# A change to a kernel

A Trainium2 kernel in raw Bass. Each change is traced through the code before it is run; then its result is given, and at the end why.

## The inputs

From the reference program:

~~~python
kernel_name = 'mk_decoder_postln_d1_seqx_r4_422b66'
~~~

The reference program's inputs, by name, type and shape:

~~~text
x: float32 [16, 128, 1024]
ctx_4096: float32 [16, 128, 1024]
L0_attn_W_in: float32 [4096, 1024]
L0_attn_conv_w: float32 [2048, 4]
L0_attn_conv_b: float32 [2048]
L0_attn_W_x: float32 [96, 2048]
L0_attn_W_dt: float32 [2048, 64]
L0_attn_b_dt: float32 [2048]
L0_attn_A_log: float32 [2048, 16]
L0_attn_D: float32 [2048]
L0_attn_W_out: float32 [1024, 2048]
L0_xattn_Wq: float32 [512, 128]
L0_xattn_Wk: float32 [512, 128]
L0_xattn_Wv: float32 [512, 128]
L0_xattn_Wo: float32 [128, 512]
L0_xattn_bo: float32 [128]
L0_xattn_g: float32 [1, 128, 1]
L0_ffn_router_w: float32 [4, 1024]
L0_ffn_A: float32 [4, 16, 1024]
L0_ffn_B: float32 [4, 1024, 16]
~~~

## The kernel

This version passes the check below. Parts that the changes do not touch are left out, as marked.

~~~python
from contextlib import ExitStack
import numpy as np
import concourse.bass as bass
from concourse import mybir
ALU = mybir.AluOpType
ACT = mybir.ActivationFunctionType
F32 = mybir.dt.float32
AX_X = mybir.AxisListType.X
LN_EXP_SET = "natural_log_exp_and_others"
SILU_SET = "silu_and_others"
P = 128
BATCH, SEQ, H = 16, 128, 1024
TOK = BATCH * SEQ
D_IN, N, R = 2048, 16, 64
DT = D_IN // P
KC = H // P
GB = 4
GT = GB * SEQ
NG = TOK // GT
QD = 4
NQ = DT // QD
TT = TOK // P
SS = R + 2 * N
HEADS, DH = 8, 64
HID = HEADS * DH
OT = HID // P
NT = H // P
NE, ER = 4, 16
RA = NE + NE * ER
SLOTS = NT + 3
KEY_SLOTS = (3, 5, 7, 9)
HALF = 512
LN_EPS, RMS_EPS = 1e-5, 1e-6
GATE_STEPS = 12
X_MM, CONV, SS_ADD = 8, 8, 4
T_DONE, SCAN, ACCD, R_ADD, FIN1, FIN, Z_MM, BM = 13, 2, 2, 2, 2, 5, 2, 13
ONE = 1
SEMS = """const_loaded xt_loaded0 xt_loaded1 xt_loaded2 xt_loaded3 pool_const rows_set bdt_loaded a_exp a_neg x_mm conv_base conv_tap conv_done u_done
# ... lines 39 to 42 left out
ln_ok x1_stored
p2_const ph_mm ph_ok gs_ok cn_loaded ct_loaded x1_loaded xres_loaded out_stored
k_mm k_max k_neg k_exp et_mm et_ok g_mm g_ok rk1 rk2 mt_mm mt_ok
q_mm q_max q_sub q_exp q_sum q_rec q_norm qt_mm qs_ok out_mm ob_ok sq_ok
ssq_mm ssq_max ssq_pow dg_ok bc_mm y2a y2_ok l2_stats l2_aggr l2_eps l2_rstd x2_ok x2t_mm x2t_ok
ra_mm gate_step lg_neg gate_exp mg_ok mgt_mm mgt_ok delta_mm x3_add x3_ok""".split()
def program(nc, a, out):
    u_d = nc.dram_tensor("u_scratch", (DT, P, TOK), F32, kind="Internal").ap()
    b_d = nc.dram_tensor("b_scratch", (N, TOK), F32, kind="Internal").ap()
    x1_d = nc.dram_tensor("x1_scratch", (NG + 1, GB, P, H), F32, kind="Internal").ap()
    with ExitStack() as ctx:
        def sb(name, shape):
            return ctx.enter_context(nc.sbuf_tensor(name, shape, F32))
        S = {name: ctx.enter_context(nc.semaphore(name)) for name in SEMS}
        arena = sb("arena", [P, 43008])
        def at(off, *dims):
            v = arena[:, off:off + int(np.prod(dims))]
            if len(dims) == 1:
                return v
            names = "abcd"[:len(dims)]
            return v.rearrange("p (%s) -> p %s" % (" ".join(names), " ".join(names)),
                               **dict(zip(names[1:], dims[1:])))
# ... lines 65 to 90 left out
        mt = at(12800, OT, P)
        qe = at(13312, NT, HID)
        qs = at(17408, OT, H)
        ob = at(21504, H)
        sq = at(22528, H)
        dg = at(23552, NT, P)
        x2 = at(24576, H)
        x2T = at(25600, KC, P)
        mg = at(26624, P)
        mgT = at(26752, P)
        x3 = at(26880, H)
# ... lines 102 to 106 left out
        rat = at(32000, KC, RA)
        bful = at(32544, H)
# ... lines 109 to 116 left out
        ident = sb("ident", [P, P])
        ones = sb("ones", [P, P])
        mhalf = sb("mhalf", [P, 3 * TT])
# ... lines 120 to 123 left out
        bov = sb("bov", [P, 2])
        gs = sb("gs", [P, 1])
# ... lines 126 to 129 left out
        qm = sb("qm", [P, 2, HEADS])
        qz = sb("qz", [P, 2, HEADS])
        qr = sb("qr", [P, 2, HEADS])
        rn = sb("rn", [P, NT])
        lg = sb("lg", [P, NE])
        nlm = sb("nlm", [P, 1])
        lex = sb("lex", [P, NE])
# ... lines 137 to 143 left out
        banks = [ctx.enter_context(nc.psum_tensor(f"banks{i}", [P, 2 * HALF], F32)) for i in range(4)]
        def bank(i):
            return banks[i // 2][:, (i % 2) * HALF:(i % 2 + 1) * HALF]
        def following(g, q):
            return (g, q + 1) if q < NQ - 1 else (g + 1, 0)
        def by_seq(ap):
            return ap.rearrange("p (b t) -> p b t", b=GB)
# ... lines 151 to 155 left out
        def sync_tile(sp, mp, par):
            m = 2 * mp + par
            sp.wait_ge(S["x_mm"], 4 * m - 4 + X_MM)
            sp.wait_ge(S["conv_done"], 4 * m - 4 + CONV)
            sp.dma_start(wxc[par], a["WinX"][bass.ds(m, 1)].rearrange("a p k -> (a p) k"))\
                .then_inc(S[f"wx_loaded{par}"], 16)
        def sync_store_u(sp, mp, par):
            m = 2 * mp + par
            sp.wait_ge(S["u_done"], 4 * m + 4)
            sp.dma_start(u_d[bass.ds(m, 1)].rearrange("a p t -> (a p) t"), ust[par])\
                .then_inc(S[f"u_stored{par}"], 16)
# ... lines 167 to 174 left out
            def gate_weights(i):
                sp.wait_ge(S["z_mm"], 4 * s + i - 1 + Z_MM)
                sp.dma_start(wz[i % 2], a["WinZ"][QD * q + i]).then_inc(S[f"wz_loaded{i % 2}"], 16)
# ... lines 178 to 196 left out
        def sync_store(sp, b):
            sp.wait_ge(S["x3_ok"], b + 1)
            sp.dma_start(out[bass.ds(b, 1)].rearrange("a p h -> (a p) h"), x3)\
                .then_inc(S["out_stored"], 16)
        def sync_context(sp, b):
            sp.wait_ge(S["k_mm"], 4 * b)
            sp.dma_start(cn, a["ctx"][bass.ds(b, 1)].rearrange("a p n -> (a p) n"))\
                .then_inc(S["cn_loaded"], 16)
# ... lines 205 to 217 left out
        def pe_dt(pe, g, q, i):
            d = QD * q + i
            nc.tensor.matmul(bank(4 + i % 2), wdt[:, d * P:(d + 1) * P], tsb[:, bass.ds(g * GT, GT)],
                             start=True, stop=True).then_inc(S["dt_mm"], 1)
# ... lines 222 to 233 left out
        def pe_step(pe, g, q, last=False):
# ... lines 235 to 237 left out
            for n in range(N):
                U = N * s + n
# ... lines 240 to 288 left out
        def pe_keys(pe, b, o):
            if o == 0:
                pe.wait_ge(S["cn_loaded"], 16 * b + 16)
            else:
                pe.wait_ge(S["k_exp"], 4 * b + o)
            for h in range(2):
                last = nc.tensor.matmul(bank(2 + h), wk[:, o * P:(o + 1) * P],
                                        cn[:, h * HALF:(h + 1) * HALF], start=True, stop=True)
            last.then_inc(S["k_mm"], 1)
        def pe_keys_turn(pe, b, t):
            if t == 0:
                pe.wait_ge(S["k_exp"], 4 * b + 4)
                pe.wait_ge(S["qs_ok"], 8 * b)
            elif t == 1:
                pe.wait_ge(S["mt_ok"], b)
            else:
                pe.wait_ge(S["et_ok"], 8 * b + t - 1)
            dst = bank(4 + 2 * (t % 2))
            for o in range(OT):
                last = nc.tensor.transpose(dst[:, o * P:(o + 1) * P], ek[:, o, t * P:(t + 1) * P],
                                           ident[:, :])
            last.then_inc(S["et_mm"], 1)
        def pe_context(pe, b, ts):
            if ts[0] == 0:
                pe.wait_ge(S["ct_loaded"], 16 * b + 16)
                pe.wait_ge(S["et_ok"], 8 * b + 8)
            for t in ts:
                last = nc.tensor.matmul(bank(6), cT[:, t, :], ekT[:, t, :], start=(t == 0),
                                        stop=(t == NT - 1))
            if ts[-1] == NT - 1:
                last.then_inc(S["g_mm"], 1)
        def pe_values(pe, b):
            pe.wait_ge(S["g_ok"], b + 1)
            for h in range(HEADS):
                rows = slice(DH * (h % 2), DH * (h % 2 + 1))
                last = nc.tensor.matmul(bank(6)[rows, (h // 2) * P:(h // 2 + 1) * P],
                                        gT[:, h * DH:(h + 1) * DH], ph[:, h, :], start=True, stop=True)
            last.then_inc(S["mt_mm"], 1)
        def pe_query(pe, b, t):
            if t == 0:
                pe.wait_ge(S["x1_loaded"], 16 * b + 16)
            pe.wait_ge(S["q_sub"], 8 * b + max(t - 1, 0))
            nc.tensor.matmul(bank(t % 2), x1[:, t * P:(t + 1) * P], wq, start=True, stop=True)\
                .then_inc(S["q_mm"], 1)
        def pe_query_turn(pe, b, r):
            pe.wait_ge(S["q_norm"], 8 * b + r + 1)
            if r == 0:
                pe.wait_ge(S["et_ok"], 8 * b + 7)
            else:
                pe.wait_ge(S["qs_ok"], 8 * b + r)
            for o in range(OT):
                last = nc.tensor.transpose(bank(4)[:, o * P:(o + 1) * P], qe[:, r, o * P:(o + 1) * P],
                                           ident[:, :])
            last.then_inc(S["qt_mm"], 1)
        def pe_sequence(pe, b, keys, tail):
            for t in range(SLOTS):
                if t < NT:
                    pe_query(pe, b, t)
                if t < 4:
                    pe_keys_turn(pe, b, 2 * t)
                    pe_keys_turn(pe, b, 2 * t + 1)
                if tail and t in PE_TAIL:
                    PE_TAIL[t](pe, b - 1)
                if keys and t in KEY_SLOTS:
                    pe_keys(pe, b + 1, KEY_SLOTS.index(t))
                if 4 <= t < 8:
                    pe_context(pe, b, (2 * t - 8, 2 * t - 7))
                if t >= 3:
# ... lines 357 to 359 left out
        def pe_attend(pe, b, h):
            if h == 0:
                pe.wait_ge(S["mt_ok"], b + 1)
                pe.wait_ge(S["qs_ok"], 8 * b + 8)
                pe.wait_ge(S["x3_add"], 2 * b + ONE)
            else:
                pe.wait_ge(S["sq_ok"], 2 * b + 1)
            for o in range(OT):
                last = nc.tensor.matmul(bank(5), mt[:, o, :], qs[:, o, h * HALF:(h + 1) * HALF],
                                        start=(o == 0), stop=(o == OT - 1))
            last.then_inc(S["out_mm"], 1)
        def pe_squares(pe, b):
            pe.wait_ge(S["sq_ok"], 2 * b + 2)
            pe.wait_ge(S["mgt_ok"], b + ONE)
            for t in range(NT):
                last = nc.tensor.matmul(bank(7)[:, t:t + 1], sq[:, t * P:(t + 1) * P], ones[:, 0:1],
                                        start=True, stop=True)
            last.then_inc(S["ssq_mm"], 1)
        def pe_norm(pe, b, h):
            if h == 0:
                pe.wait_ge(S["dg_ok"], b + 1 + ONE)
                pe.wait_ge(S["sq_ok"], 2 * b + 2)
            else:
                pe.wait_ge(S["y2a"], 2 * b + 1)
            nc.tensor.matmul(bank(5), ones[:, :], dg[:, 4 * h:4 * h + 4, :].rearrange("p a c -> p (a c)"),
                             start=True, stop=True).then_inc(S["bc_mm"], 1)
        def pe_x2_turn(pe, b, h):
            if h == 0:
                pe.wait_ge(S["x2_ok"], b + 1)
                pe.wait_ge(S["y2a"], 2 * b + 2)
            else:
                pe.wait_ge(S["x2t_ok"], 2 * b + 1)
            for k in range(4):
                last = nc.tensor.transpose(bank(5)[:, k * P:(k + 1) * P],
                                           x2[:, h * HALF + k * P:h * HALF + (k + 1) * P], ident[:, :])
            last.then_inc(S["x2t_mm"], 1)
        def pe_router(pe, b):
            pe.wait_ge(S["x2t_ok"], 2 * b + 2)
            for k in range(KC):
                last = nc.tensor.matmul(bank(7)[:, P:P + RA], x2T[:, k, :], rat[:, k, :], start=(k == 0),
                                        stop=(k == KC - 1))
            last.then_inc(S["ra_mm"], 1)
        def pe_gated(pe, b):
            pe.wait_ge(S["mg_ok"], b + 1)
            nc.tensor.transpose(bank(7)[:, 2 * P:3 * P], mg, ident[:, :]).then_inc(S["mgt_mm"], 1)
        def pe_experts(pe, b, h):
            if h == 0:
                pe.wait_ge(S["mgt_ok"], b + 1 + ONE)
                pe.wait_ge(S["x2t_ok"], 2 * b + 2)
            else:
                pe.wait_ge(S["x3_add"], 2 * b + 1 + ONE)
            nc.tensor.matmul(bank(5), mgT, bful[:, h * HALF:(h + 1) * HALF], start=True, stop=True)\
                .then_inc(S["delta_mm"], 1)
        PE_TAIL = {
            0: lambda pe, b: pe_attend(pe, b, 0),
            1: lambda pe, b: (pe_attend(pe, b, 1), pe_squares(pe, b)),
            2: lambda pe, b: pe_norm(pe, b, 0),
            3: lambda pe, b: pe_norm(pe, b, 1),
            5: lambda pe, b: pe_x2_turn(pe, b, 0),
            6: lambda pe, b: pe_x2_turn(pe, b, 1),
            7: pe_router,
            8: pe_gated,
            9: lambda pe, b: pe_experts(pe, b, 0),
            10: lambda pe, b: pe_experts(pe, b, 1),
        }
        def act_softplus(act, g, q, tiles):
            s = NQ * g + q
            if tiles[0] == 0:
                act.wait_ge(S["dtu_ok"], s + ONE)
            for i in tiles:
                d = dt[q % 2][:, i, :]
                act.wait_ge(S["dt_mm"], 4 * s + i + 1)
                nc.scalar.activation(d, bank(4 + i % 2), ACT.Abs).then_inc(S["dt_abs"], 1)
                act.wait_ge(S["dt_abs"], 4 * s + i + 1)
                nc.scalar.activation(d, d, ACT.Exp, scale=-1.0).then_inc(S["dt_exp"], 1)
                act.wait_ge(S["dt_exp"], 4 * s + i + 1)
                nc.scalar.activation(d, d, ACT.Ln, bias=1.0).then_inc(S["dt_ln"], 1)
        def act_step(act, g, q, last=False):
            s = NQ * g + q
# ... lines 439 to 459 left out
        def act_keys(act, b, o):
            act.wait_ge(S["k_neg"], 4 * b + o + 1)
            if o == 0:
                act.wait_ge(S["et_mm"], 8 * b)
                act.wait_ge(S["rk1"], b)
            nc.scalar.activation(ek[:, o, :], banks[1][:, :], ACT.Exp, bias=nkm[:, o:o + 1],
                                 accum_out=ksum[:, o:o + 1]).then_inc(S["k_exp"], 1)
        def act_sequence(act, b, keys, tail):
            for t in range(SLOTS):
# ... lines 469 to 482 left out
                if t >= 3:
                    r = t - 3
                    act.wait_ge(S["qt_mm"], 8 * b + r + 1)
                    if r == 0:
                        act.wait_ge(S["out_mm"], 2 * b)
                    nc.scalar.activation(qs[:, :, r * P:(r + 1) * P],
                                         bank(4).rearrange("p (o n) -> p o n", o=OT), ACT.Copy)\
                        .then_inc(S["qs_ok"], 1)
                if t == 7:
                    act.wait_ge(S["g_mm"], b + 1)
                    act.wait_ge(S["mt_mm"], b)
                    nc.scalar.activation(gT, bank(6), ACT.Copy).then_inc(S["g_ok"], 1)
        def act_attended(act, b, h):
            half = slice(h * HALF, (h + 1) * HALF)
            act.wait_ge(S["out_mm"], 2 * b + h + 1)
            if h == 0:
                act.wait_ge(S["y2_ok"], b)
                act.wait_ge(S["ssq_mm"], b)
            nc.scalar.activation(ob[:, half], bank(5), ACT.Identity, bias=bov[:, 0:1])\
                .then_inc(S["ob_ok"], 1)
            nc.scalar.activation(sq[:, half], bank(5), ACT.Square, bias=bov[:, 0:1]).then_inc(S["sq_ok"], 1)
        def act_x2_turned(act, b, h):
            act.wait_ge(S["x2t_mm"], 2 * b + h + 1)
            if h == 0:
                act.wait_ge(S["ra_mm"], b)
            nc.scalar.activation(x2T[:, 4 * h:4 * h + 4, :], bank(5).rearrange("p (k t) -> p k t", k=4),
                                 ACT.Copy).then_inc(S["x2t_ok"], 1)
        def act_gate(act, b):
            act.wait_ge(S["lg_neg"], b + 1)
            nc.scalar.activation(lex[:, :], lg[:, :], ACT.Exp, bias=nlm[:, :]).then_inc(S["gate_exp"], 1)
        def act_gated_turned(act, b):
            act.wait_ge(S["mgt_mm"], b + 1)
            nc.scalar.activation(mgT, bank(7)[:, 2 * P:3 * P], ACT.Copy).then_inc(S["mgt_ok"], 1)
        ACT_TAIL = {
            0: lambda act, b: act_attended(act, b, 0),
            1: lambda act, b: act_attended(act, b, 1),
            5: lambda act, b: act_x2_turned(act, b, 0),
            6: lambda act, b: act_x2_turned(act, b, 1),
            7: act_gate,
            8: act_gated_turned,
        }
        def pool_rstd(pool, g):
            pool.wait_ge(S["ln_eps"], g + 1)
            nc.gpsimd.tensor_tensor(ve1[:, :], ve1[:, :], mhalf[:, 0:GB], ALU.pow).then_inc(S["ln_rstd"], 1)
        def pool_sequence(pool, b, tail):
            for t in range(NT):
                if tail and t == 2:
                    pool_norm(pool, b - 1)
                pool.wait_ge(S["q_rec"], 8 * b + t + 1)
                v = qe[:, t, :].rearrange("p (h d) -> p h d", h=HEADS)
                nc.gpsimd.tensor_tensor(v, v, qr[:, t % 2, :][:, :, None].broadcast_to([P, HEADS, DH]),
                                        ALU.mult).then_inc(S["q_norm"], 1)
                if tail and t == 3:
                    pool_rstd2(pool, b - 1, 0)
            if tail:
                pool_rstd2(pool, b - 1, 1)
        def pool_norm(pool, b):
            pool.wait_ge(S["ssq_max"], b + 1)
            nc.gpsimd.tensor_tensor(rn[:, :], rn[:, :], mhalf[:, 0:NT], ALU.pow).then_inc(S["ssq_pow"], 1)
            pool.wait_ge(S["ssq_pow"], b + 1)
            pool.wait_ge(S["bc_mm"], 2 * b + ONE)
            nc.gpsimd.tensor_tensor(dg, ident[:, :][:, None, :].broadcast_to([P, NT, P]),
                                    rn[:, :][:, :, None].broadcast_to([P, NT, P]), ALU.mult)\
                .then_inc(S["dg_ok"], 1)
        def pool_rstd2(pool, b, k):
            pool.wait_ge(S["l2_eps"], 2 * b + k + 1)
            nc.gpsimd.tensor_tensor(ve1[:, 0:1], ve1[:, 0:1], mhalf[:, 0:1], ALU.pow)\
                .then_inc(S["l2_rstd"], 1)
        def dve_dt(dve, g, q, tiles):
            s = NQ * g + q
            for i in tiles:
                d = dt[q % 2][:, i, :]
                dve.wait_ge(S["dt_ln"], 4 * s + i + 1)
                nc.vector.scalar_tensor_tensor(d, bank(4 + i % 2), 0.0, d, ALU.max, ALU.add)\
                    .then_inc(S["dt_ok"], 1)
        def dve_scan(dve, g, q, n, i):
            U = N * (NQ * g + q) + n
            if i == 0:
                dve.wait_ge(S["bm_ok"], U + 1 + BM)
            dve.wait_ge(S["exp_ok"], 4 * U + i + 1)
            h = hb[n % 4][:, i * GT:(i + 1) * GT]
            nc.vector.tensor_tensor_scan(h, bank(i % 2), h, 0.0, ALU.mult, ALU.add)\
                .then_inc(S["scan_ok"], 1)
# ... lines 566 to 580 left out
        def dve_out(dve, s, c):
            v = rbuf[:, c // 2, (c % 2) * HALF:(c % 2 + 1) * HALF]
            dve.wait_ge(S["o_mm"], 8 * s + c + 1 + ONE)
            dve.wait_ge(S["r_added"], 8 * s + R_ADD)
            nc.vector.tensor_tensor(v, bank(6 + c % 2), v, ALU.add).then_inc(S["r_added"], 1)
# ... lines 586 to 599 left out
        def dve_ln_apply(dve, g):
            dve.wait_ge(S["ln_rstd"], g + 1)
            for t in range(GB):
                nc.vector.tensor_scalar(rbuf[:, t, :], rbuf[:, t, :], mv1[:, t, 0:1], ve1[:, t:t + 1],
                                        ALU.subtract, ALU.mult).then_inc(S["ln_ok"], 1)
        def dve_group(dve, g, last):
            dve.wait_ge(S["acc_ok"], 64 * 4 * g + ACCD)
            nc.vector.tensor_copy(cg[:, :, :], cbt[:, bass.ds(GB * g, GB), :]).then_inc(S["cg_ok"], 1)
            for q in range(NQ):
                dve_step(dve, g, q, last and q == NQ - 1)
# ... lines 610 to 633 left out
            def skip(i):
                dve.wait_ge(S["yt_mm"], 4 * s + i + 1 + ONE)
                nc.vector.scalar_tensor_tensor(yq[:, i, :], uq[q % 2][:, i, :],
                                               dsk[:, QD * q + i:QD * q + i + 1], bank(4 + i % 2),
                                               ALU.mult, ALU.add).then_inc(S["fin1"], 1)
# ... lines 639 to 645 left out
        def dve_keys(dve, b, o):
            dve.wait_ge(S["k_mm"], 4 * b + o + 1)
            nc.vector.tensor_reduce(km[:, o:o + 1], banks[1][:, :], AX_X, ALU.max).then_inc(S["k_max"], 1)
            dve.wait_ge(S["k_max"], 4 * b + o + 1)
            if o == 0:
                dve.wait_ge(S["k_exp"], 4 * b)
            nc.vector.tensor_scalar(nkm[:, o:o + 1], km[:, o:o + 1], -1.0, None, ALU.mult)\
                .then_inc(S["k_neg"], 1)
        def dve_keys_scale(dve, b):
            dve.wait_ge(S["k_exp"], 4 * b + 4)
            nc.vector.reciprocal(rk[:, :], ksum[:, :]).then_inc(S["rk1"], 1)
            dve.wait_ge(S["rk1"], b + 1)
            nc.vector.tensor_scalar(rk[:, :], rk[:, :], DH ** -0.5, None, ALU.mult).then_inc(S["rk2"], 1)
# ... lines 659 to 665 left out
        def dve_sequence(dve, b, keys, tail):
            def start(t):
                ps = bank(t % 2).rearrange("p (h d) -> p h d", h=HEADS)
                dve.wait_ge(S["q_mm"], 8 * b + t + 1)
                nc.vector.tensor_reduce(qm[:, t % 2, :], ps, AX_X, ALU.max).then_inc(S["q_max"], 1)
                dve.wait_ge(S["q_max"], 8 * b + t + 1)
                if tail:
                    dve.wait_ge(S["qt_mm"], 8 * b - 7 + t)
                nc.vector.tensor_tensor(qe[:, t, :].rearrange("p (h d) -> p h d", h=HEADS), ps,
                                        qm[:, t % 2, :][:, :, None].broadcast_to([P, HEADS, DH]),
                                        ALU.subtract).then_inc(S["q_sub"], 1)
            def denominator(t):
                dve.wait_ge(S["q_exp"], 8 * b + t + 1)
                nc.vector.tensor_reduce(qz[:, t % 2, :], qe[:, t, :].rearrange("p (h d) -> p h d", h=HEADS),
                                        AX_X, ALU.add).then_inc(S["q_sum"], 1)
                dve.wait_ge(S["q_sum"], 8 * b + t + 1)
                if t >= 2:
                    dve.wait_ge(S["q_norm"], 8 * b + t - 1)
                nc.vector.reciprocal(qr[:, t % 2, :], qz[:, t % 2, :]).then_inc(S["q_rec"], 1)
            for t in range(SLOTS):
                if t < NT:
                    start(t)
                if 1 <= t <= NT:
                    denominator(t - 1)
                if t == 8:
                    dve_values(dve, b)
                if tail and t in DVE_TAIL:
                    DVE_TAIL[t](dve, b - 1)
                if t == 2:
                    dve_keys_scale(dve, b)
                if keys and t in KEY_SLOTS:
                    dve_keys(dve, b + 1, KEY_SLOTS.index(t))
        def dve_squares(dve, b):
            dve.wait_ge(S["ssq_mm"], b + 1)
            dve.wait_ge(S["dg_ok"], b + ONE)
            nc.vector.tensor_scalar(rn[:, :], bank(7)[:, 0:NT], 1e-24, None, ALU.max)\
                .then_inc(S["ssq_max"], 1)
        def dve_norm_stats(dve, b, k, src):
            for h in range(2):
                nc.vector.bn_stats(st1[:, 0, h, :], src[:, h * HALF:(h + 1) * HALF])\
                    .then_inc(S["l2_stats"], 1)
            dve.wait_ge(S["l2_stats"], 4 * b + 2 * k + 2)
            nc.vector.memset(idle[:, :], 0.0)
            nc.vector.bn_aggr(mv1[:, 0, :], st1[:, 0, :, :].rearrange("p a s -> p (a s)"))\
                .then_inc(S["l2_aggr"], 1)
            dve.wait_ge(S["l2_aggr"], 2 * b + k + 1)
            nc.vector.tensor_scalar(ve1[:, 0:1], mv1[:, 0, 1:2], LN_EPS, None, ALU.add)\
                .then_inc(S["l2_eps"], 1)
        def dve_norm_apply(dve, b, k, src, dst, done):
            dve.wait_ge(S["l2_rstd"], 2 * b + k + 1)
            nc.vector.tensor_scalar(dst, src, mv1[:, 0, 0:1], ve1[:, 0:1], ALU.subtract, ALU.mult)\
                .then_inc(S[done], 1)
        def dve_scaled(dve, b, h):
            half = slice(h * HALF, (h + 1) * HALF)
            dve.wait_ge(S["bc_mm"], 2 * b + h + 1 + ONE)
            dve.wait_ge(S["ob_ok"], 2 * b + 2)
            dve.wait_ge(S["gs_ok"], 1)
            nc.vector.scalar_tensor_tensor(ob[:, half], ob[:, half], gs[:, 0:1], bank(5), ALU.mult,
                                           ALU.mult).then_inc(S["y2a"], 1)
        def dve_second_sum(dve, b):
            dve.wait_ge(S["y2a"], 2 * b + 2)
            dve.wait_ge(S["xres_loaded"], 16 * b + 16)
            dve.wait_ge(S["x3_add"], 2 * b + ONE)
            nc.vector.tensor_tensor(x2, ob, xres, ALU.add).then_inc(S["y2_ok"], 1)
            dve.wait_ge(S["y2_ok"], b + 1)
            dve_norm_stats(dve, b, 0, x2)
        def dve_second_norm(dve, b):
            dve_norm_apply(dve, b, 0, x2, x2, "x2_ok")
        def dve_gates(dve, b):
            step = [0]
            def small(ins):
                step[0] += 1
                ins.then_inc(S["gate_step"], 1)
                dve.wait_ge(S["gate_step"], GATE_STEPS * b + step[0])
            ra = bank(7)[:, P:P + RA]
            of_j = lg[:, :][:, None, :].broadcast_to([P, NE, NE])
            of_e = lg[:, :][:, :, None].broadcast_to([P, NE, NE])
            dve.wait_ge(S["ra_mm"], b + 1)
            small(nc.vector.tensor_copy(lg[:, :], ra[:, 0:NE]))
            small(nc.vector.tensor_reduce(nlm[:, :], lg[:, :], AX_X, ALU.max))
            nc.vector.tensor_scalar(nlm[:, :], nlm[:, :], -1.0, None, ALU.mult).then_inc(S["lg_neg"], 1)
            small(nc.vector.tensor_tensor(cgt[:, :, :], of_j, of_e, ALU.is_gt))
            small(nc.vector.tensor_tensor(cge[:, :, :], of_j, of_e, ALU.is_ge))
# ... lines 749 to 759 left out
                                    gate[:, :][:, :, None].broadcast_to([P, NE, ER]), ALU.mult)\
                .then_inc(S["mg_ok"], 1)
            assert step[0] == GATE_STEPS
        def dve_third_sum(dve, b, h):
            half = slice(h * HALF, (h + 1) * HALF)
            dve.wait_ge(S["delta_mm"], 2 * b + h + 1)
            if h == 0:
                dve.wait_ge(S["out_stored"], 16 * b + ONE)
            nc.vector.tensor_tensor(x3[:, half], bank(5), x2[:, half], ALU.add).then_inc(S["x3_add"], 1)
            if h == 1:
                dve.wait_ge(S["x3_add"], 2 * b + 2 + ONE)
                dve_norm_stats(dve, b, 1, x3)
                dve_norm_apply(dve, b, 1, x3, x3, "x3_ok")
        DVE_TAIL = {
            2: dve_squares,
            3: lambda dve, b: dve_scaled(dve, b, 0),
            4: lambda dve, b: (dve_scaled(dve, b, 1), dve_second_sum(dve, b)),
            5: dve_second_norm,
            7: dve_gates,
            9: lambda dve, b: dve_third_sum(dve, b, 0),
            10: lambda dve, b: dve_third_sum(dve, b, 1),
        }
        block = ctx.enter_context(nc.Block())
        @block.sync
        def _(sp):
            for name in ("out_stored", "u_stored0", "u_stored1"):
                sp.sem_inc(S[name], ONE)
            for i in range(NG):
                sp.dma_start(xT[:, :, i * GT:(i + 1) * GT], a["xT"][:, :, i * GT:(i + 1) * GT])\
                    .then_inc(S[f"xt_loaded{i}"], 16)
                if i == 0:
                    sync_tile(sp, 0, 0)
                    for dst, name in consts0:
                        sp.dma_start(dst, a[name]).then_inc(S["const_loaded"], 16)
            sync_tile(sp, 0, 1)
            sp.wait_ge(S["rows_set"], 1)
            sp.dma_start(wdt[96:97, :], a["b_dt"]).then_inc(S["bdt_loaded"], 16)
            with nc.sync.Fori(1, DT // 2) as mp:
                for par in range(2):
                    sync_tile(sp, mp, par)
                    sync_store_u(sp, mp - 1, par)
            for par in range(2):
                sync_store_u(sp, DT // 2 - 1, par)
            sp.wait_ge(S["bt_rows"], TT // 4)
            sp.dma_start(b_d[:, :], tsb[R:R + N, :]).then_inc(S["b_stored"], 16)
            sp.wait_ge(S["b_stored"], 16)
            sp.wait_ge(S["u_stored0"], 8 * 16 + ONE)
            sp.wait_ge(S["u_stored1"], 8 * 16 + ONE)
            sp.wait_ge(S["phase0_c"], 1)
            sp.wait_ge(S["bt_mm"], TT // 4)
            with nc.sync.Fori(0, NG) as g:
                for q in range(NQ):
                    sync_step(sp, g, q)
            sp.wait_ge(S["o_mm"], 8 * NG * NQ + ONE)
            sp.dma_start(wo, a["WoutT"][NQ - 1]).then_inc(S["wo_loaded"], 16)
            sp.wait_ge(S["ln_ok"], GB * (NG + 1))
            sp.dma_start(x1_d[NG].rearrange("b p h -> p b h"), rbuf[:, :, :]).then_inc(S["x1_stored"], 16)
            sp.wait_ge(S["x1_stored"], 16 * (NG + 1))
            sp.wait_ge(S["o_mm"], 8 * (NG * NQ + 1) + ONE)
            for dst, name in consts2:
                sp.dma_start(dst, a[name]).then_inc(S["p2_const"], 16)
            sync_context(sp, 0)
            for b in range(2):
                sync_seq(sp, b)
            with nc.sync.Fori(2, BATCH - 1) as b:
                sync_seq(sp, b, store=b - 2)
            sync_seq(sp, BATCH - 1, store=BATCH - 3, context=False)
            sync_store(sp, BATCH - 2)
            sync_store(sp, BATCH - 1)
            sp.wait_ge(S["out_stored"], 16 * BATCH + ONE)
        @block.tensor
        def _(pe):
            pe.sem_inc(S["x_mm"], X_MM)
            for name in ("ss_mm", "o_mm", "yt_mm", "bc_mm"):
                pe.sem_inc(S[name], ONE)
            pe.sem_inc(S["t_done"], T_DONE)
            pe.sem_inc(S["z_mm"], Z_MM)
            def through_wx(mp, par):
                m = 2 * mp + par
                for j in range(4):
                    pe.wait_ge(S["u_done"], 4 * m + j + 1)
                    pe.wait_ge(S["ss_added"], 4 * m + j + 1)
                    for i in range(4):
                        t = 4 * j + i
                        last = nc.tensor.matmul(bank(4 + j)[:, i * SS:(i + 1) * SS],
                                                ust[par][:, t * P:(t + 1) * P],
                                                wxT[:, bass.ds(m, 1), :].rearrange("p a s -> p (a s)"),
                                                start=True, stop=True)
                    last.then_inc(S["ss_mm"], 1)
            pe.wait_ge(S["const_loaded"], C0)
            with nc.tensor.Fori(0, DT // 2) as mp:
# ... lines 851 to 903 left out
                PE_TAIL[t](pe, BATCH - 1)
        @block.scalar
        def _(act):
            for name in ("mgt_ok",):
                act.sem_inc(S[name], ONE)
            act.wait_ge(S["const_loaded"], C0)
            act.preload_act_table_set(LN_EXP_SET)
            nc.scalar.activation(a_sb[:, :, :], a_sb[:, :, :], ACT.Exp).then_inc(S["a_exp"], 1)
            act.preload_act_table_set(SILU_SET)
            with nc.scalar.Fori(0, DT // 2) as mp:
                for x in range(8):
                    par, tg = divmod(x, 4)
                    m = 2 * mp + par
                    count = 8 * mp + x + 1
                    act.wait_ge(S["x_mm"], count + X_MM)
                    nc.scalar.activation(cv[x % 2], bank(tg), ACT.Identity, bias=wxc[par][:, H + 4:H + 5],
                                         scale=wxc[par][:, H + 3:H + 4])\
                        .then_inc(S["conv_base"], 1)
                    if tg == 0:
                        act.wait_ge(S[f"u_stored{par}"], 16 * mp + ONE)
                        act.wait_ge(S["ss_mm"], 8 * mp + ONE)
                    act.wait_ge(S["conv_done"], count + CONV)
                    nc.scalar.activation(ust[par][:, tg * GT:(tg + 1) * GT], cv[x % 2], ACT.Silu)\
                        .then_inc(S["u_done"], 1)
            act.preload_act_table_set(LN_EXP_SET)
            act.wait_ge(S["da_zero"], 1)
            act.wait_ge(S["a_neg"], 1)
            act_softplus(act, 0, 0, range(QD))
            with nc.scalar.Fori(0, NG - 1) as g:
                for q in range(NQ):
                    act_step(act, g, q)
            for q in range(NQ):
                act_step(act, NG - 1, q, last=(q == NQ - 1))
            act.wait_ge(S["p2_const"], C2)
            for o in range(OT):
                act_keys(act, 0, o)
            act_sequence(act, 0, keys=True, tail=False)
            with nc.scalar.Fori(1, BATCH - 1) as b:
                act_sequence(act, b, keys=True, tail=True)
            act_sequence(act, BATCH - 1, keys=False, tail=True)
            for t in sorted(ACT_TAIL):
                ACT_TAIL[t](act, BATCH - 1)
        @block.gpsimd
        def _(pool):
            pool.sem_inc(S["bm_ok"], BM)
            for name in ("dtu_ok", "dg_ok"):
                pool.sem_inc(S[name], ONE)
            nc.gpsimd.memset(ident[:, :], 0.0)
            nc.gpsimd.memset(ones[:, :], 1.0)
            nc.gpsimd.memset(mhalf[:, :], -0.5)
            nc.gpsimd.memset(rbuf[:, :, :], 0.0)
            nc.gpsimd.memset(upper[:, :, :], 0.0)
            nc.gpsimd.memset(lower[:, :, :], 0.0).then_inc(S["phase0_zero"], 1)
            pool.wait_ge(S["phase0_zero"], 1)
            for e in range(NE):
                if e < NE - 1:
                    nc.gpsimd.memset(upper[:, e, e + 1:NE], 1.0)
                if e > 0:
                    nc.gpsimd.memset(lower[:, e, 0:e], 1.0)
            nc.gpsimd.affine_select(out=ident[:, :], in_=ident[:, :], compare_op=ALU.not_equal, fill=1.0,
                                    base=0, pattern=[[-1, P]], channel_multiplier=1)\
                .then_inc(S["pool_const"], 1)
            pool.wait_ge(S["ss_mean"], 2)
            flat3 = ss3[:, :, :].rearrange("p a t -> p (a t)")
            nc.gpsimd.tensor_tensor(flat3, flat3, mhalf[:, :], ALU.pow).then_inc(S["ss_rstd"], 1)
            nc.gpsimd.memset(yq, 0.0).then_inc(S["phase0_zero"], 1)
            with nc.gpsimd.Fori(0, NG) as g:
                for q in range(NQ):
                    s = NQ * g + q
                    pool.wait_ge(S["dt_ok"], 4 * s + 4)
                    pool.wait_ge(S[f"u_loaded{q % 2}"], 16 * (2 * g + q // 2 + 1))
                    pool.wait_ge(S["bm_ok"], N * s + BM)
                    nc.gpsimd.tensor_tensor(dtu, dt[q % 2], uq[q % 2], ALU.mult).then_inc(S["dtu_ok"], 1)
                    pool.wait_ge(S["dtu_ok"], s + 1 + ONE)
                    for n in range(N):
                        if q == 0 and n % 4 == 0:
                            pool.wait_ge(S[f"brep_loaded{n // 4}"], 16 * g + 16)
                        pool.wait_ge(S["t_done"], 4 * (N * s + n) - 12 + T_DONE)
                        nc.gpsimd.tensor_tensor(
                            hb[n % 4].rearrange("p (i t) -> p i t", i=QD), dtu,
                            brep[:, n:n + 1, :].broadcast_to([P, QD, GT]), ALU.mult)\
                            .then_inc(S["bm_ok"], 1)
                        if q == 1 and n == 4:
                            pool_rstd(pool, g)
            pool_rstd(pool, NG)
            pool.wait_ge(S["o_mm"], 8 * (NG * NQ + 1) + ONE)
            pool_sequence(pool, 0, tail=False)
            with nc.gpsimd.Fori(1, BATCH) as b:
                pool_sequence(pool, b, tail=True)
            pool_norm(pool, BATCH - 1)
            pool_rstd2(pool, BATCH - 1, 0)
            pool_rstd2(pool, BATCH - 1, 1)
        @block.vector
        def _(dve):
# ... lines 998 to 1078 left out
            dve.wait_ge(S["p2_const"], C2)
            nc.vector.memset(bful[NE * ER:P, :], 0.0).then_inc(S["rows_set"], 1)
            nc.vector.memset(mg[:, NE * ER:P], 0.0).then_inc(S["rows_set"], 1)
            dve.wait_ge(S["ph_mm"], 1)
            nc.vector.tensor_copy(ph, banks[0][:, :].rearrange("p (h c) -> p h c", h=HEADS))\
                .then_inc(S["ph_ok"], 1)
            nc.vector.tensor_scalar(gs[:, :], bov[:, 1:2], float(np.sqrt(SEQ)), None, ALU.mult)\
                .then_inc(S["gs_ok"], 1)
            for o in range(OT):
                dve_keys(dve, 0, o)
            dve_sequence(dve, 0, keys=True, tail=False)
            with nc.vector.Fori(1, BATCH - 1) as b:
# ... lines 1091 to 1129 left out
def kernel(**inputs):
# ... lines 1131 to 1134 left out
    aps = {k[3:]: nc.dram_tensor(k, v.shape, mybir.dt.from_np(v.dtype), kind="ExternalInput").ap()
           for k, v in arrays.items()}
    out = nc.dram_tensor("out", (BATCH, SEQ, H), F32, kind="ExternalOutput").ap()
# ... lines 1138 to 1141 left out
~~~

## The check

Each version is built for the chip and then run in the instruction-level simulator with its race detector on. The run must end, and the outputs must be finite and agree with the reference within bounds. A version can fail by a data race, a semaphore race, a deadlock, NaN or inf, wrong values, a read of memory that it has not written, or a refusal by the build. The simulator fills memory that was never written with NaN and refuses most reads of bytes that still belong to an earlier tile.

## Change 1, to the kernel above

~~~diff
--- before.py
+++ after.py
@@ -43,8 +43,8 @@
 ln_ok x1_stored
 p2_const ph_mm ph_ok gs_ok cn_loaded ct_loaded x1_loaded xres_loaded out_stored
 k_mm k_max k_neg k_exp et_mm et_ok g_mm g_ok rk1 rk2 mt_mm mt_ok
-q_mm q_max q_sub q_exp q_sum q_rec q_norm qt_mm qs_ok out_mm ob_ok sq_ok
-ssq_mm ssq_max ssq_pow dg_ok bc_mm y2a y2_ok l2_stats l2_aggr l2_eps l2_rstd x2_ok x2t_mm x2t_ok
+q_mm q_max q_sub q_exp q_sum q_rec q_norm qt_mm qs_ok out_mm sq_ok
+ssq_mm ssq_ln rnorm_ok y2a y2_ok l2_stats l2_aggr l2_eps l2_rstd x2_ok x2t_mm x2t_ok
 ra_mm gate_step lg_neg gate_exp mg_ok mgt_mm mgt_ok delta_mm x3_add x3_ok""".split()
 def program(nc, a, out):
     u_d = nc.dram_tensor("u_scratch", (DT, P, TOK), F32, kind="Internal").ap()
@@ -93,7 +93,7 @@
         qs = at(17408, OT, H)
         ob = at(21504, H)
         sq = at(22528, H)
-        dg = at(23552, NT, P)
+        rnorm = at(23552, H)
         x2 = at(24576, H)
         x2T = at(25600, KC, P)
         mg = at(26624, P)
@@ -130,7 +130,7 @@
         qm = sb("qm", [P, 2, HEADS])
         qz = sb("qz", [P, 2, HEADS])
         qr = sb("qr", [P, 2, HEADS])
-        rn = sb("rn", [P, NT])
+        gb = sb("gb", [P, 1])
         lg = sb("lg", [P, NE])
         nlm = sb("nlm", [P, 1])
         lex = sb("lex", [P, NE])
@@ -344,13 +344,13 @@
             for t in range(SLOTS):
                 if t < NT:
                     pe_query(pe, b, t)
+                if keys and t in KEY_SLOTS:
+                    pe_keys(pe, b + 1, KEY_SLOTS.index(t))
                 if t < 4:
                     pe_keys_turn(pe, b, 2 * t)
                     pe_keys_turn(pe, b, 2 * t + 1)
                 if tail and t in PE_TAIL:
                     PE_TAIL[t](pe, b - 1)
-                if keys and t in KEY_SLOTS:
-                    pe_keys(pe, b + 1, KEY_SLOTS.index(t))
                 if 4 <= t < 8:
                     pe_context(pe, b, (2 * t - 8, 2 * t - 7))
                 if t >= 3:
@@ -361,66 +361,45 @@
             if h == 0:
                 pe.wait_ge(S["mt_ok"], b + 1)
                 pe.wait_ge(S["qs_ok"], 8 * b + 8)
-                pe.wait_ge(S["x3_add"], 2 * b + ONE)
-            else:
-                pe.wait_ge(S["sq_ok"], 2 * b + 1)
+            pe.wait_ge(S["x3_add"], 2 * b + ONE)
             for o in range(OT):
-                last = nc.tensor.matmul(bank(5), mt[:, o, :], qs[:, o, h * HALF:(h + 1) * HALF],
+                last = nc.tensor.matmul(bank(5 + 2 * h), mt[:, o, :], qs[:, o, h * HALF:(h + 1) * HALF],
                                         start=(o == 0), stop=(o == OT - 1))
             last.then_inc(S["out_mm"], 1)
-        def pe_squares(pe, b):
-            pe.wait_ge(S["sq_ok"], 2 * b + 2)
-            pe.wait_ge(S["mgt_ok"], b + ONE)
-            for t in range(NT):
-                last = nc.tensor.matmul(bank(7)[:, t:t + 1], sq[:, t * P:(t + 1) * P], ones[:, 0:1],
-                                        start=True, stop=True)
-            last.then_inc(S["ssq_mm"], 1)
-        def pe_norm(pe, b, h):
-            if h == 0:
-                pe.wait_ge(S["dg_ok"], b + 1 + ONE)
-                pe.wait_ge(S["sq_ok"], 2 * b + 2)
-            else:
-                pe.wait_ge(S["y2a"], 2 * b + 1)
-            nc.tensor.matmul(bank(5), ones[:, :], dg[:, 4 * h:4 * h + 4, :].rearrange("p a c -> p (a c)"),
-                             start=True, stop=True).then_inc(S["bc_mm"], 1)
-        def pe_x2_turn(pe, b, h):
-            if h == 0:
-                pe.wait_ge(S["x2_ok"], b + 1)
-                pe.wait_ge(S["y2a"], 2 * b + 2)
-            else:
-                pe.wait_ge(S["x2t_ok"], 2 * b + 1)
-            for k in range(4):
-                last = nc.tensor.transpose(bank(5)[:, k * P:(k + 1) * P],
-                                           x2[:, h * HALF + k * P:h * HALF + (k + 1) * P], ident[:, :])
-            last.then_inc(S["x2t_mm"], 1)
+        def pe_squares(pe, b, h):
+            pe.wait_ge(S["sq_ok"], 2 * b + h + 1)
+            nc.tensor.matmul(bank(5 + 2 * h), ones[:, :], sq[:, h * HALF:(h + 1) * HALF],
+                             start=True, stop=True).then_inc(S["ssq_mm"], 1)
+        def pe_x2_turn(pe, b):
+            pe.wait_ge(S["x2_ok"], b + 1)
+            pe.wait_ge(S["ssq_ln"], 2 * b + 2)
+            for k in range(KC):
+                last = nc.tensor.transpose(bank(5 + 2 * (k // 4))[:, k % 4 * P:(k % 4 + 1) * P],
+                                           x2[:, k * P:(k + 1) * P], ident[:, :])
+                if k % 4 == 3:
+                    last.then_inc(S["x2t_mm"], 1)
         def pe_router(pe, b):
             pe.wait_ge(S["x2t_ok"], 2 * b + 2)
             for k in range(KC):
-                last = nc.tensor.matmul(bank(7)[:, P:P + RA], x2T[:, k, :], rat[:, k, :], start=(k == 0),
+                last = nc.tensor.matmul(bank(5)[:, 0:RA], x2T[:, k, :], rat[:, k, :], start=(k == 0),
                                         stop=(k == KC - 1))
             last.then_inc(S["ra_mm"], 1)
         def pe_gated(pe, b):
             pe.wait_ge(S["mg_ok"], b + 1)
-            nc.tensor.transpose(bank(7)[:, 2 * P:3 * P], mg, ident[:, :]).then_inc(S["mgt_mm"], 1)
-        def pe_experts(pe, b, h):
-            if h == 0:
-                pe.wait_ge(S["mgt_ok"], b + 1 + ONE)
-                pe.wait_ge(S["x2t_ok"], 2 * b + 2)
-            else:
-                pe.wait_ge(S["x3_add"], 2 * b + 1 + ONE)
-            nc.tensor.matmul(bank(5), mgT, bful[:, h * HALF:(h + 1) * HALF], start=True, stop=True)\
-                .then_inc(S["delta_mm"], 1)
+            nc.tensor.transpose(bank(7)[:, 0:P], mg, ident[:, :]).then_inc(S["mgt_mm"], 1)
+        def pe_experts(pe, b):
+            pe.wait_ge(S["mgt_ok"], b + 1)
+            for h in range(2):
+                nc.tensor.matmul(bank(5 + 2 * h), mgT, bful[:, h * HALF:(h + 1) * HALF], start=True,
+                                 stop=True).then_inc(S["delta_mm"], 1)
         PE_TAIL = {
             0: lambda pe, b: pe_attend(pe, b, 0),
-            1: lambda pe, b: (pe_attend(pe, b, 1), pe_squares(pe, b)),
-            2: lambda pe, b: pe_norm(pe, b, 0),
-            3: lambda pe, b: pe_norm(pe, b, 1),
-            5: lambda pe, b: pe_x2_turn(pe, b, 0),
-            6: lambda pe, b: pe_x2_turn(pe, b, 1),
-            7: pe_router,
-            8: pe_gated,
-            9: lambda pe, b: pe_experts(pe, b, 0),
-            10: lambda pe, b: pe_experts(pe, b, 1),
+            1: lambda pe, b: pe_attend(pe, b, 1),
+            2: lambda pe, b: (pe_squares(pe, b, 0), pe_squares(pe, b, 1)),
+            5: pe_x2_turn,
+            6: pe_router,
+            7: pe_gated,
+            8: pe_experts,
         }
         def act_softplus(act, g, q, tiles):
             s = NQ * g + q
@@ -496,38 +475,47 @@
             half = slice(h * HALF, (h + 1) * HALF)
             act.wait_ge(S["out_mm"], 2 * b + h + 1)
             if h == 0:
+                act.wait_ge(S["gs_ok"], 2)
                 act.wait_ge(S["y2_ok"], b)
-                act.wait_ge(S["ssq_mm"], b)
-            nc.scalar.activation(ob[:, half], bank(5), ACT.Identity, bias=bov[:, 0:1])\
-                .then_inc(S["ob_ok"], 1)
-            nc.scalar.activation(sq[:, half], bank(5), ACT.Square, bias=bov[:, 0:1]).then_inc(S["sq_ok"], 1)
-        def act_x2_turned(act, b, h):
-            act.wait_ge(S["x2t_mm"], 2 * b + h + 1)
-            if h == 0:
-                act.wait_ge(S["ra_mm"], b)
-            nc.scalar.activation(x2T[:, 4 * h:4 * h + 4, :], bank(5).rearrange("p (k t) -> p k t", k=4),
-                                 ACT.Copy).then_inc(S["x2t_ok"], 1)
+                act.wait_ge(S["ssq_mm"], 2 * b)
+            nc.scalar.activation(sq[:, half], bank(5 + 2 * h), ACT.Square, bias=bov[:, 0:1])
+            nc.scalar.activation(ob[:, half], bank(5 + 2 * h), ACT.Identity, bias=gb[:, 0:1],
+                                 scale=gs[:, 0:1]).then_inc(S["sq_ok"], 1)
+        def act_norm(act, b):
+            act.wait_ge(S["y2a"], b)
+            for h in range(2):
+                act.wait_ge(S["ssq_mm"], 2 * b + h + 1)
+                nc.scalar.activation(rnorm[:, h * HALF:(h + 1) * HALF], bank(5 + 2 * h), ACT.Ln)\
+                    .then_inc(S["ssq_ln"], 1)
+            act.wait_ge(S["ssq_ln"], 2 * b + 2)
+            nc.scalar.activation(rnorm, rnorm, ACT.Exp, scale=-0.5).then_inc(S["rnorm_ok"], 1)
+        def act_x2_turned(act, b):
+            for h in range(2):
+                act.wait_ge(S["x2t_mm"], 2 * b + h + 1)
+                if h == 0:
+                    act.wait_ge(S["ra_mm"], b)
+                nc.scalar.activation(x2T[:, 4 * h:4 * h + 4, :],
+                                     bank(5 + 2 * h).rearrange("p (k t) -> p k t", k=4), ACT.Copy)\
+                    .then_inc(S["x2t_ok"], 1)
         def act_gate(act, b):
             act.wait_ge(S["lg_neg"], b + 1)
             nc.scalar.activation(lex[:, :], lg[:, :], ACT.Exp, bias=nlm[:, :]).then_inc(S["gate_exp"], 1)
         def act_gated_turned(act, b):
             act.wait_ge(S["mgt_mm"], b + 1)
-            nc.scalar.activation(mgT, bank(7)[:, 2 * P:3 * P], ACT.Copy).then_inc(S["mgt_ok"], 1)
+            nc.scalar.activation(mgT, bank(7)[:, 0:P], ACT.Copy).then_inc(S["mgt_ok"], 1)
         ACT_TAIL = {
             0: lambda act, b: act_attended(act, b, 0),
             1: lambda act, b: act_attended(act, b, 1),
-            5: lambda act, b: act_x2_turned(act, b, 0),
-            6: lambda act, b: act_x2_turned(act, b, 1),
-            7: act_gate,
-            8: act_gated_turned,
+            2: act_norm,
+            5: act_x2_turned,
+            6: act_gate,
+            7: act_gated_turned,
         }
         def pool_rstd(pool, g):
             pool.wait_ge(S["ln_eps"], g + 1)
             nc.gpsimd.tensor_tensor(ve1[:, :], ve1[:, :], mhalf[:, 0:GB], ALU.pow).then_inc(S["ln_rstd"], 1)
         def pool_sequence(pool, b, tail):
             for t in range(NT):
-                if tail and t == 2:
-                    pool_norm(pool, b - 1)
                 pool.wait_ge(S["q_rec"], 8 * b + t + 1)
                 v = qe[:, t, :].rearrange("p (h d) -> p h d", h=HEADS)
                 nc.gpsimd.tensor_tensor(v, v, qr[:, t % 2, :][:, :, None].broadcast_to([P, HEADS, DH]),
@@ -536,14 +524,6 @@
                     pool_rstd2(pool, b - 1, 0)
             if tail:
                 pool_rstd2(pool, b - 1, 1)
-        def pool_norm(pool, b):
-            pool.wait_ge(S["ssq_max"], b + 1)
-            nc.gpsimd.tensor_tensor(rn[:, :], rn[:, :], mhalf[:, 0:NT], ALU.pow).then_inc(S["ssq_pow"], 1)
-            pool.wait_ge(S["ssq_pow"], b + 1)
-            pool.wait_ge(S["bc_mm"], 2 * b + ONE)
-            nc.gpsimd.tensor_tensor(dg, ident[:, :][:, None, :].broadcast_to([P, NT, P]),
-                                    rn[:, :][:, :, None].broadcast_to([P, NT, P]), ALU.mult)\
-                .then_inc(S["dg_ok"], 1)
         def pool_rstd2(pool, b, k):
             pool.wait_ge(S["l2_eps"], 2 * b + k + 1)
             nc.gpsimd.tensor_tensor(ve1[:, 0:1], ve1[:, 0:1], mhalf[:, 0:1], ALU.pow)\
@@ -695,11 +675,6 @@
                     dve_keys_scale(dve, b)
                 if keys and t in KEY_SLOTS:
                     dve_keys(dve, b + 1, KEY_SLOTS.index(t))
-        def dve_squares(dve, b):
-            dve.wait_ge(S["ssq_mm"], b + 1)
-            dve.wait_ge(S["dg_ok"], b + ONE)
-            nc.vector.tensor_scalar(rn[:, :], bank(7)[:, 0:NT], 1e-24, None, ALU.max)\
-                .then_inc(S["ssq_max"], 1)
         def dve_norm_stats(dve, b, k, src):
             for h in range(2):
                 nc.vector.bn_stats(st1[:, 0, h, :], src[:, h * HALF:(h + 1) * HALF])\
@@ -715,15 +690,11 @@
             dve.wait_ge(S["l2_rstd"], 2 * b + k + 1)
             nc.vector.tensor_scalar(dst, src, mv1[:, 0, 0:1], ve1[:, 0:1], ALU.subtract, ALU.mult)\
                 .then_inc(S[done], 1)
-        def dve_scaled(dve, b, h):
-            half = slice(h * HALF, (h + 1) * HALF)
-            dve.wait_ge(S["bc_mm"], 2 * b + h + 1 + ONE)
-            dve.wait_ge(S["ob_ok"], 2 * b + 2)
-            dve.wait_ge(S["gs_ok"], 1)
-            nc.vector.scalar_tensor_tensor(ob[:, half], ob[:, half], gs[:, 0:1], bank(5), ALU.mult,
-                                           ALU.mult).then_inc(S["y2a"], 1)
         def dve_second_sum(dve, b):
-            dve.wait_ge(S["y2a"], 2 * b + 2)
+            dve.wait_ge(S["rnorm_ok"], b + 1)
+            dve.wait_ge(S["sq_ok"], 2 * b + 2)
+            nc.vector.scalar_tensor_tensor(ob, rnorm, 1e12, ob, ALU.min, ALU.mult).then_inc(S["y2a"], 1)
+            dve.wait_ge(S["y2a"], b + 1)
             dve.wait_ge(S["xres_loaded"], 16 * b + 16)
             dve.wait_ge(S["x3_add"], 2 * b + ONE)
             nc.vector.tensor_tensor(x2, ob, xres, ALU.add).then_inc(S["y2_ok"], 1)
@@ -737,7 +708,7 @@
                 step[0] += 1
                 ins.then_inc(S["gate_step"], 1)
                 dve.wait_ge(S["gate_step"], GATE_STEPS * b + step[0])
-            ra = bank(7)[:, P:P + RA]
+            ra = bank(5)[:, 0:RA]
             of_j = lg[:, :][:, None, :].broadcast_to([P, NE, NE])
             of_e = lg[:, :][:, :, None].broadcast_to([P, NE, NE])
             dve.wait_ge(S["ra_mm"], b + 1)
@@ -760,24 +731,23 @@
                                     gate[:, :][:, :, None].broadcast_to([P, NE, ER]), ALU.mult)\
                 .then_inc(S["mg_ok"], 1)
             assert step[0] == GATE_STEPS
-        def dve_third_sum(dve, b, h):
-            half = slice(h * HALF, (h + 1) * HALF)
-            dve.wait_ge(S["delta_mm"], 2 * b + h + 1)
-            if h == 0:
-                dve.wait_ge(S["out_stored"], 16 * b + ONE)
-            nc.vector.tensor_tensor(x3[:, half], bank(5), x2[:, half], ALU.add).then_inc(S["x3_add"], 1)
-            if h == 1:
-                dve.wait_ge(S["x3_add"], 2 * b + 2 + ONE)
-                dve_norm_stats(dve, b, 1, x3)
-                dve_norm_apply(dve, b, 1, x3, x3, "x3_ok")
+        def dve_third_sum(dve, b):
+            dve.wait_ge(S["out_stored"], 16 * b + ONE)
+            for h in range(2):
+                half = slice(h * HALF, (h + 1) * HALF)
+                dve.wait_ge(S["delta_mm"], 2 * b + h + 1)
+                nc.vector.tensor_tensor(x3[:, half], bank(5 + 2 * h), x2[:, half], ALU.add)\
+                    .then_inc(S["x3_add"], 1)
+        def dve_third_stats(dve, b):
+            dve.wait_ge(S["x3_add"], 2 * b + 2 + ONE)
+            dve_norm_stats(dve, b, 1, x3)
         DVE_TAIL = {
-            2: dve_squares,
-            3: lambda dve, b: dve_scaled(dve, b, 0),
-            4: lambda dve, b: (dve_scaled(dve, b, 1), dve_second_sum(dve, b)),
-            5: dve_second_norm,
-            7: dve_gates,
-            9: lambda dve, b: dve_third_sum(dve, b, 0),
-            10: lambda dve, b: dve_third_sum(dve, b, 1),
+            3: dve_second_sum,
+            4: dve_second_norm,
+            6: dve_gates,
+            8: dve_third_sum,
+            9: dve_third_stats,
+            10: lambda dve, b: dve_norm_apply(dve, b, 1, x3, x3, "x3_ok"),
         }
         block = ctx.enter_context(nc.Block())
         @block.sync
@@ -830,7 +800,7 @@
         @block.tensor
         def _(pe):
             pe.sem_inc(S["x_mm"], X_MM)
-            for name in ("ss_mm", "o_mm", "yt_mm", "bc_mm"):
+            for name in ("ss_mm", "o_mm", "yt_mm"):
                 pe.sem_inc(S[name], ONE)
             pe.sem_inc(S["t_done"], T_DONE)
             pe.sem_inc(S["z_mm"], Z_MM)
@@ -904,8 +874,6 @@
                 PE_TAIL[t](pe, BATCH - 1)
         @block.scalar
         def _(act):
-            for name in ("mgt_ok",):
-                act.sem_inc(S[name], ONE)
             act.wait_ge(S["const_loaded"], C0)
             act.preload_act_table_set(LN_EXP_SET)
             nc.scalar.activation(a_sb[:, :, :], a_sb[:, :, :], ACT.Exp).then_inc(S["a_exp"], 1)
@@ -946,7 +914,7 @@
         @block.gpsimd
         def _(pool):
             pool.sem_inc(S["bm_ok"], BM)
-            for name in ("dtu_ok", "dg_ok"):
+            for name in ("dtu_ok",):
                 pool.sem_inc(S[name], ONE)
             nc.gpsimd.memset(ident[:, :], 0.0)
             nc.gpsimd.memset(ones[:, :], 1.0)
@@ -990,7 +958,6 @@
             pool_sequence(pool, 0, tail=False)
             with nc.gpsimd.Fori(1, BATCH) as b:
                 pool_sequence(pool, b, tail=True)
-            pool_norm(pool, BATCH - 1)
             pool_rstd2(pool, BATCH - 1, 0)
             pool_rstd2(pool, BATCH - 1, 1)
         @block.vector
@@ -1084,6 +1051,8 @@
                 .then_inc(S["ph_ok"], 1)
             nc.vector.tensor_scalar(gs[:, :], bov[:, 1:2], float(np.sqrt(SEQ)), None, ALU.mult)\
                 .then_inc(S["gs_ok"], 1)
+            dve.wait_ge(S["gs_ok"], 1)
+            nc.vector.tensor_tensor(gb[:, :], gs[:, :], bov[:, 0:1], ALU.mult).then_inc(S["gs_ok"], 1)
             for o in range(OT):
                 dve_keys(dve, 0, o)
             dve_sequence(dve, 0, keys=True, tail=False)
~~~

### Trace

1. Hunks in order.
   - SEMS: drops ob_ok, ssq_max, ssq_pow, dg_ok, bc_mm; adds ssq_ln, rnorm_ok.
   - Arena: `dg` at 23552 becomes `rnorm` [P,1024]. `rn` [P,8] becomes `gb` [P,1].
   - pe_sequence: pe_keys (banks 2, 3) moves ahead of the key turns and the tail.
   - PE tail: attend, squares, x2 turn and experts use banks 5 and 7; router uses bank 5, gated bank 7; slots are renumbered.
   - ACT tail: new attended pair, act_norm (Ln, Exp), both x2 turns in one slot.
   - Pool: pool_norm and the dg_ok preset go.
   - DVE: squares and scaled go; second sum, gates, third sum and stats move.
   - Presets of bc_mm and mgt_ok go; `gb` is computed at setup and gs_ok reaches 2.

2. Names and space. `rnorm` covers 23552 to 24575 and x2 starts at 24576, the same 1024 words as dg. `gb` is smaller than rn. The printed code after the diff names none of the removed semaphores or buffers. sync_seq is left out, and whether it waits on y2a (now one per b, formerly two) is not visible.

3. Does the moved pe_keys overwrite banks 2, 3 too early? At slot 3, pe_keys(b+1, 0) waits only for cn_loaded 16(b+1)+16. Their last readers are the exps of b. Slot 0's pe_keys_turn(b,0) waited `k_exp >= 4b+4` on the same queue, and each ACT exp waits k_neg, hence the DVE max. All reads are over.

4. Can the move close a cycle? For b=1: pe_keys(2,0) has no wait on ACT. act_keys(2,0) waits k_neg 9, et_mm 16 and rk1 2. PE issues turns 6, 7 of slot 3 right after the keys, and turn 7 needs et_ok 14, not any key. rk1 2 comes from DVE slot 2. k_neg 9 comes from DVE slot 3, behind dve_second_sum(0), which needs rnorm_ok 1, from ACT slot 2 and PE slot 2. At slot 5 PE waits k_exp 9 before the x2 turn; ACT slot 5 waits x2t_mm. This holds if act_keys(2,0) is issued before ACT's slot 5 tail; the act_sequence lines that place it are left out. The same KEY_SLOTS placement would put it at slot 3. No printed line makes a cycle.

5. Bank 5, one trip, b=0.
   - attend h=0 waits x3_add 1 and mt_ok 1. ACT reads after out_mm 1 and increments sq_ok.
   - squares h=0 overwrites after sq_ok 1. ACT Ln reads after ssq_mm 1.
   - x2 turn writes after ssq_ln 2 and x2_ok 1. ACT copies after x2t_mm 1.
   - router writes after x2t_ok 2. DVE gates read `bank(5)[:, 0:RA]` after ra_mm 1.
   - experts h=0 sits behind pe_gated, which waited mg_ok 1, the last gate instruction. Some gate lines are left out, but all are on DVE before that increment, and the gate_step waits close the printed ones.
   - third sum reads after delta_mm 1. attend(1) waits x3_add 3: preset 1 plus two.
   The chain is closed.

6. Bank 7. attend h=1 now also waits x3_add 2b+1; squares h=1 waits sq_ok 2b+2; the x2 turn waits ssq_ln 2b+2; gated follows the router's x2t_ok 2b+2 wait; experts h=1 waits mgt_ok b+1, after ACT copied mgT. For b=0 the earlier reader is dve_out in phase 1; mt_ok 1 comes after g_ok and phase 2's values. The increment itself is in dve_values, left out. Key turns and context use banks 4 and 6, so they stay apart from bank 7.

7. Is `mgt_ok >= b+1` right without the preset? The preset ONE and the old `+ ONE` go together, and pe_squares, its other user, is gone. At b=15 the count reaches 16.

8. Does the Square without an increment leave PE reading sq early? Both ACTIVATEs share one queue, and sq_ok hangs on the following Identity. The Trainium skill's PSUM page calls the ScalarE queue strict FIFO, and says attached updates fire on completion of the instruction. Here Identity does not read sq. PE is the reader, behind the later instruction's increment. The passing setup uses the form on Pool, with ident's memset covered by the last memset's increment. A small risk remains, since FIFO is not stated there as completion order of writes.

9. WAR on SBUF. sq: ACT waits ssq_mm 2b, both earlier squares done. ob: ACT waits y2_ok b, so the sum that read it is done. rnorm: act_norm waits y2a b; DVE increments once per b. Trips: b=0 waits 0, b=7 waits 7, b=15 waits 15. In-place Exp waits ssq_ln 2b+2, both Ln halves. x2T waits ra_mm b. x2 is rewritten only after x3_add 2b+1, both third sums of b-1. x3 waits out_stored 16b+1 once, before both halves.

10. DVE reads. scalar_tensor_tensor waits rnorm_ok b+1 and sq_ok 2b+2, then y2a b+1 before `x2 = ob + xres`. Both tensor inputs are SBUF from partition 0. `gb` waits gs_ok 1 for gs; ACT waits gs_ok 2 before using either. Only DVE increments gs_ok.

11. Arithmetic. ob becomes gs*x + gs*bias = gs*(x+bias). sq = (x+bias)^2. ones.T @ sq puts each column's sum on all partitions. exp(-0.5 ln s) = s^-0.5; `min 1e12` equals the former max 1e-24. A column sum of exactly zero would give inf inside Ln, but attended values plus bias over 128 rows give no reason for that. Ln and Exp share the set in use. Ones is now a full [P,P] stationary operand, 512 output columns, one bank.

12. Slot order for stalls. DVE slot 3 makes l2_eps 2b+1. Pool's rstd2(.,0) follows q_norm(3), whose q_rec comes from denominator(3) in DVE slot 4, ahead of slot 4's dve_second_norm. ACT slot 5 copies; PE slot 6 routes; DVE slot 6 gates with ACT slot 6; PE slot 7 turns mg; ACT slot 7 copies; PE slot 8 experts; DVE slot 8 sums; slot 9 stats. Pool's rstd2(.,1) follows t=7, whose q_rec is at DVE slot 8; slot 10 applies. From Pool, PE query turns need only q_norm, up to 8b+8, ahead of that rstd2.

13. mv1, ve1, st1 reuse. Second stats (slot 9) come after the apply of slot 4, behind DVE's wait for x3_add 2b+2+ONE, which later DVE instructions raise; apply k=1 at slot 10 precedes the next trip's stats, which stand behind DVE's waits for y2a and y2_ok. ve1 is handed to Pool and back by l2_eps and l2_rstd: 2b+1, 2b+2. On the last trip, the sorted tails run 3, 4, 6, 8, 9, 10 with Pool's two rstd2 calls in that order, so x3_ok reaches 16.

14. Weighing. No printed line gives a fault. The riskiest new accesses are squares and x2 turns into bank 7, closed by sq_ok 2b+2 and `ssq_ln >= 2b+2`; next is Square's missing increment, covered by the later Identity's. Unseen sync_seq and act_sequence lines leave some doubt. The forecast is a pass.

Verdict before the run: it passes the check (chance of passing: 83 in 100).

### Result

The version passed the check.

## Why change 1 passed

A near version deadlocked:

~~~text
DeadlockException: Deadlock detected!
simulate(): machine quiescent with 29 timeline(s) still parked — deadlock:
  Core 0: DVE waits for PE, PE waits for DVE.
  The program has branches, so an instruction said to be still to come may never run.
  Core 0: DVE is stuck at I-14495 (TensorReduce, kernel.py:650): q_mm (Sem190) is 10 and must be >= 11. PE I-5540 (Matmult, ker
~~~

From that version to this one:

~~~diff
--- before.py
+++ after.py
@@ -362,5 +362,5 @@
                 pe.wait_ge(S["mt_ok"], b + 1)
                 pe.wait_ge(S["qs_ok"], 8 * b + 8)
-            pe.wait_ge(S["x3_add"], 2 * b + h + ONE)
+            pe.wait_ge(S["x3_add"], 2 * b + ONE)
             for o in range(OT):
                 last = nc.tensor.matmul(bank(5 + 2 * h), mt[:, o, :], qs[:, o, h * HALF:(h + 1) * HALF],
~~~

The risky edit is in `pe_attend`: half 1 moves to bank 7 and now takes the same wait as half 0, `pe.wait_ge(S["x3_add"], 2 * b + ONE)`. It must cover the third sums of `b-1`, the last readers of banks 5 and 7, and ask nothing of `b` itself. Two increments come per `b` and the waits imply a preset of 1, so for b=0 both halves need 1, and for b=1 both need 3.

The near version asks `2 * b + h + ONE`. For b=0, h=1 that is 2, first reached by `dve_third_sum(0)`, which DVE issues in tail slot 8 of the trip for b=1. That sum needs the experts' matmuls, which PE issues after `pe_attend(0, 1)`, so the wait depends on its own result.

The message fits. DVE is at the TensorReduce of `start(2)` for b=1, where `8 * b + t + 1` is 11. q_mm is 10 because PE issued the queries of slots 0 and 1 and then likely stopped at `pe_attend(0, 1)` in slot 1, before the third query; the PE wait is cut off in the print.

The deciding rule comes from the code: an in-order queue cannot wait for a count that needs its own later instructions.

The trace in hindsight. The forecast was right. Steps 5 and 6 decided it: they give the x3_add wait for half 1 as 2b+1 and recount it for b=1 as 3, "preset 1 plus two". Neither asks outright whether a larger count would close a cycle; step 12's slot order only implies it.

Step 7 is false in "pe_squares, its other user, is gone": `pe_squares` remains, and its `mgt_ok` wait was removed.

Step 4 rests on the left-out placement of `act_keys`, step 6 on the increment in `dve_values`, and step 13 on the last DVE tail loop. The pass settles these, and the unseen `sync_seq`, for the simulator only. Whether Square's writes are complete on a chip when the later Identity increments `sq_ok` was not run there.

To carry over. When the halves of a tile move to separate PSUM banks and a reuse wait is rewritten, work out its threshold for the first trip and each half. Confirm that the increment reaching it does not depend on instructions later on the waiting queue.
